# A change to a kernel

A Trainium2 kernel in raw Bass. Each change is traced through the code before it is run; then its result is given, and at the end why.

## The inputs

From the reference program:

~~~python
kernel_name = 'mk_xattn_ffn_d2_seqx_r4_f1dec4'
~~~

The reference program's inputs, by name, type and shape:

~~~text
x: float32 [4, 512, 512]
ctx_1024: float32 [4, 512, 256]
L0_xattn_Wq: float32 [128, 256]
L0_xattn_bq: float32 [128]
L0_xattn_Wk: float32 [128, 256]
L0_xattn_bk: float32 [128]
L0_ffn_gate_cp: float32 [8134]
L0_ffn_up_cp: float32 [8134]
L0_ffn_down_cp: float32 [8134]
L1_xattn_in_proj_w: float32 [512, 256]
L1_xattn_conv_w: float32 [512, 1, 4]
L1_xattn_conv_b: float32 [512]
L1_xattn_x_proj_w: float32 [48, 512]
L1_xattn_dt_proj_w: float32 [512, 16]
L1_xattn_dt_proj_b: float32 [512]
L1_xattn_A_log: float32 [512, 16]
L1_xattn_D: float32 [512]
L1_ffn_gate_kernel: float32 [512, 32]
L1_ffn_gate_proj: float32 [32, 512, 192]
L1_ffn_up_proj: float32 [32, 512, 192]
L1_ffn_down_proj: float32 [32, 192, 512]
~~~

## The kernel

This version passes the check below. Parts that the changes do not touch are left out, as marked.

~~~python
from contextlib import ExitStack
import numpy as np
import concourse.bass as bass
from concourse import mybir
ds = bass.ds
F32 = mybir.dt.float32
F32R = mybir.dt.float32r
F16 = mybir.dt.float16
U8, I32, U32 = mybir.dt.uint8, mybir.dt.int32, mybir.dt.uint32
ALU = mybir.AluOpType
ACT = mybir.ActivationFunctionType
AX = mybir.AxisListType.X
P = 128
NB, L, D = 4, 512, 512
DC = 256
KC = D // P
LT = L // P
NT = NB * LT
DK = 128
DI, NS, R, TAPS = 512, 16, 16, 4
INTER = 2048
NE, M, TOPK = 32, 192, 8
EPS = 1e-5
# ... lines 24 to 28 left out
NSEL = 3 * 2 * KC * 4
ROW = D + NE + 1
GUW, MR = 2 * M, M - P
UNROLL = 8
HALF = UNROLL // 2
AHEAD = UNROLL - 2
NTILE = -(-(NB * L * TOPK // P + NE - 1) // UNROLL) * UNROLL
NMETA = NTILE + UNROLL
NSTEP = NMETA + 2
PADS = 4
# ... lines 39 to 50 left out
def spline_constants():
# ... lines 52 to 70 left out
    powers = np.zeros((3, KC, 2, 4, KC, 2, P), np.float32)
    y = np.arange(P) * r
    for c in range(KC):
        for ab in range(2):
            for p in range(4):
# ... lines 76 to 78 left out
                powers[0, c, ab, p, c, ab] = high
                powers[1, c, ab, p, c, ab] = full - high
                powers[2, c, ab, p, c, ab] = high
    second = (i.reshape(-1, P) != ia[:, None]).T.astype(np.uint8)
    by_gate = second.reshape(P, NG, GW, KC).transpose(1, 0, 3, 2).reshape(NG, P, KC * GW)
    by_down = second.reshape(P, D, NG, 2).transpose(2, 0, 3, 1).reshape(NG, P, 2 * D)
    masks = np.concatenate([by_gate, by_down], 2)
    return (table.reshape(P, INTER).astype(np.float32), taps, select.reshape(P, NSEL), powers.reshape(NSEL, KC, 2, P), masks)
def build(nc, a):
    ctx = ExitStack()
    def dram(name, shape):
        return nc.dram_tensor(name, shape, F32).ap()
    dt_d, dtu_d, y0_d, y1_d = (dram(n, (NB, P, KC, L)) for n in ("dt_d", "dtu_d", "y0_d", "y1_d"))
    bc_d = dram("bc_d", (NB, 2 * NS, L))
    rows_d = dram("rows_d", (NB * L + PADS * P, ROW))
    coef_d = dram("coef_d", (NSEL, 3, INTER))
    with ctx:
        X = ctx.enter_context(nc.sbuf_tensor("X", [P, NT, D], F32))
# ... lines 97 to 124 stand in the diff
        wqT, wkT = sb("wqT", [P, 2, DK]), sb("wkT", [P, 2, DK])
        bq, bk = sb("bq", [P, 1]), sb("bk", [P, 1])
        inwT = sb("inwT", [P, 2, DI])
        convw, convb = sb("convw", [P, KC, TAPS]), sb("convb", [P, KC])
        xpT = sb("xpT", [P, KC, XP])
        dpT, dpb, Dp = sb("dpT", [XD, DI], F32R), sb("dpb", [P, KC]), sb("Dp", [P, KC])
# ... lines 131 to 138 stand in the diff
        xdbl, xbc = sb("xdbl", [XD, L], F32R), sb("xbc", [XP, L])
        pos, ex, one, ln = (sb(n, [P, KC, L]) for n in ("pos", "ex", "one", "ln"))
        dtv, dtu, du = (sb(n, [P, KC, L]) for n in ("dtv", "dtu", "du"))
        taps, table, select = sb("taps", [P, 3, INTER]), sb("table", [P, INTER]), sb("select", [P, NSEL])
        coef = sb("coef", [NSEL, 3, L], F32R)
        raw_dp, raw_pw = pos[0:XD, 0, :], dtu[0:NSEL, :, :].rearrange("p k l -> p (k l)")[:, 0:KC * 2 * P].rearrange("p (k h n) -> p k h n", k=KC, h=2)
        LOW = slice(2 * NSEL // 3, NSEL)
        ld_r, r_done, c_ps, c_hi, c_lo, coef_out = (sem(n) for n in ("ld_r", "r_done", "c_ps", "c_hi", "c_lo", "coef_out"))
        ld_in, ld_first, ld_x, ld_qk, ld_w, ld_ctx = (sem(n) for n in ("ld_in", "ld_first", "ld_x", "ld_qk", "ld_w", "ld_ctx"))
        qk_ps, qk_sb = sem("qk_ps"), sem("qk_sb")
        in_ps, conv_seed, conv_step, conv_done, u_done = (sem(n) for n in ("in_ps", "conv_seed", "conv_step", "conv_done", "u_done"))
        ln_step, ln_root, xn_done, xT_ps, xT_sb = (sem(n) for n in ("ln_step", "ln_root", "xn_done", "xT_ps", "xT_sb"))
        e_ps, row_max, att_exp, att_inv, att_done = (sem(n) for n in ("e_ps", "row_max", "att_exp", "att_inv", "att_done"))
        aT_ps, aT_act, aT_dve, o_ps, x1_done = (sem(n) for n in ("aT_ps", "aT_act", "aT_dve", "o_ps", "x1_done"))
        xd_ps, xd_hi, xd_lo, xd_sb, dt_ps, dt_abs, dt_pos = (sem(n) for n in ("xd_ps", "xd_hi", "xd_lo", "xd_sb", "dt_ps", "dt_abs", "dt_pos"))
        sp_exp, sp_one, sp_ln, sp_fix, dt_done = (sem(n) for n in ("sp_exp", "sp_one", "sp_ln", "sp_fix", "dt_done"))
        dtu_done, du_done, stored, negA_exp = (sem(n) for n in ("dtu_done", "du_done", "stored", "negA_exp"))
# ... lines 156 to 158 left out
        def _(sp):
            def load_ctx(b):
                sp.dma_start(ctxT[:, :, :], a["ctxT"][b]).then_inc(ld_ctx, 16)
            def load_x(b, loaded):
                sp.dma_start(X[:, b * LT:(b + 1) * LT, :], a["x"][b].rearrange("(t p) n -> p t n", p=P)).then_inc(loaded, 16)
# ... lines 164 to 174 left out
            for b in range(NB):
# ... lines 176 to 179 left out
                for wait, dst, src in ((xd_sb, bc_d[b], xbc[XD:XP, :]),
# ... lines 181 to 185 left out
                sp.dma_start(coef_d[:, :, b * L:(b + 1) * L], coef[:, :, :].bitcast(F32)).then_inc(coef_out, 16)
                sp.wait_ge(dtu_done, b + 1)
                sp.dma_start(dtu_d[b], dtu[:, :, :]).then_inc(stored, 16)
                if b == 1:
                    sp.wait_ge(coef_out, 16 * 2)
                    sp.dma_start(first_coef[:, :].bitcast(F32).rearrange("r (t w) -> r t w", t=2), coef_d[:, 0:2, 0:GW]).then_inc(ld_w, 16)
                    sp.dma_start(words[:, :], a["masks"][0]).then_inc(ld_w, 16)
# ... lines 193 to 258 left out
        def _(act):
            def prepare(function):
                act.activation(warm[:, :], convb[:, 0:1], function, scale=0.0)
            def root(b):
                act.wait_ge(ln_step, b * 5 + 3)
                act.activation(rstd[:, :], rstd[:, :], ACT.Sqrt).then_inc(ln_root, 1)
            def root_kept():
                act.wait_ge(ln_step, NB * 5 + 3)
                act.activation(kept[:, 0, 0:2 * LT], kept[:, 0, 0:2 * LT], ACT.Sqrt).then_inc(ln_root, 1)
            def normal(b):
# ... lines 269 to 271 left out
                for t in range(LT):
                    act.activation(xn[:, t, :], X[:, b * LT + t, :], ACT.Identity, bias=shift[:, t:t + 1], scale=rstd[:, t:t + 1]).then_inc(xn_done, 1)
            def silu(b, e):
                act.wait_ge(conv_done, b * 4 + e + 1)
                act.activation(u[:, e, :], conv[:, e, :], ACT.Silu, bias=convb[:, e:e + 1]).then_inc(u_done, 1)
            def turned(b, k):
                act.wait_ge(xT_ps, b * 4 + k + 1)
                act.activation(XT[:, k, :], bank[(6 + k) % 8][:, :], ACT.Copy).then_inc(xT_sb, 1)
            act.wait_ge(ld_in, 16 * 3)
            prepare(ACT.Sqrt)
            for b in range(NB):
                for e in range(KC):
# ... lines 284 to 287 left out
                    act.activation(conv[:, e, :], bank[2 + e][:, :], ACT.Copy, scale=convw[:, e, TAPS - 1:TAPS]).then_inc(conv_seed, 1)
# ... lines 289 to 292 left out
                act.activation(qT[:, :], bank[0][:, :], ACT.Identity, bias=bq[:, 0:1]).then_inc(qk_sb, 1)
# ... lines 294 to 298 left out
                act.activation(kT[:, :], bank[1][:, :], ACT.Identity, bias=bk[:, 0:1]).then_inc(qk_sb, 1)
# ... lines 300 to 340 left out
                for n in range(3):
                    act.wait_ge(c_ps, b * 3 + n + 1)
                    act.activation(coef[:, n, :], bank[2 + n][0:NSEL, :], ACT.Copy).then_inc(c_hi, 1)
# ... lines 344 to 350 left out
        def _(v):
            def ln_sums(b):
# ... lines 353 to 356 left out
                v.sem_inc(passed)
# ... lines 358 to 361 left out
                v.tensor_scalar(rstd[:, :], mv[:, 0:LT, 1], EPS, None, ALU.add).then_inc(ln_step, 1)
            def ln_scale(b):
                v.wait_ge(ln_root, b + 1)
                v.reciprocal(rstd[:, :], rstd[:, :]).then_inc(ln_step, 1)
                v.wait_ge(ln_step, b * 5 + 4)
                v.scalar_tensor_tensor(out=shift[:, :], in0=mv[:, 0:LT, 0], scalar=-1.0, in1=rstd[:, :], op0=ALU.mult, op1=ALU.mult).then_inc(ln_step, 1)
# ... lines 368 to 371 left out
            def kept_variance():
                v.wait_ge(ln_step, NB * 5 + 1)
                v.sem_inc(passed)
# ... lines 375 to 378 left out
                v.tensor_scalar(kept[:, 0, 0:2 * LT], mv[:, :, 1], EPS, None, ALU.add).then_inc(ln_step, 1)
            def kept_scale():
                v.wait_ge(ln_root, NB + 1)
                v.reciprocal(kept[:, 0, 0:2 * LT], kept[:, 0, 0:2 * LT]).then_inc(ln_step, 1)
# ... lines 383 to 385 left out
            for b in range(NB):
# ... lines 387 to 421 left out
                for m in range(4):
                    v.tensor_scalar(att[:, m, :], att[:, m, :], rinv[:, m:m + 1], None, ALU.mult).then_inc(att_done, 1)
# ... lines 424 to 429 left out
                for k in range(2, 4):
                    v.wait_ge(aT_ps, b * 4 + k + 1)
                    v.tensor_copy(attT[:, k, :], bank[2 + k][:, :]).then_inc(aT_dve, 1)
# ... lines 433 to 448 left out
                for n in range(3):
                    v.wait_ge(c_hi, b * 3 + n + 1)
                    v.tensor_tensor(coef[LOW, n, :], bank[2 + n][LOW, :], coef[LOW, n, :], ALU.subtract).then_inc(c_lo, 1)
                for t in range(LT):
# ... lines 453 to 456 left out
                    v.tensor_tensor(X[:, b * LT + t, :], bank[O_BANK[t]][:, :], X[:, b * LT + t, :], ALU.add).then_inc(x1_done, 1)
            kept_scale()
        @block.gpsimd
        def _(g):
# ... lines 461 to 466 left out
            g.dma_start(raw_pw[:, :, :, :], a["powers"]).then_inc(ld_r, 16)
# ... lines 468 to 483 left out
def ln_statistics(v, X, st, mv, rstd, stats, root, n):
    for t in range(NT):
        i = v.bn_stats(st[:, t, :], X[:, t, :])
    i.then_inc(stats, 1)
    v.wait_ge(stats, 4 * n + 1)
    for t in range(NT):
        i = v.bn_aggr(mv[:, t, :], st[:, t, :])
    i.then_inc(stats, 1)
    v.wait_ge(stats, 4 * n + 2)
    v.tensor_scalar(rstd[:, :], mv[:, :, 1], EPS, None, ALU.add).then_inc(stats, 1)
    v.wait_ge(root, n + 1)
    v.reciprocal(rstd[:, :], rstd[:, :]).then_inc(stats, 1)
    v.wait_ge(stats, 4 * n + 4)
def ln_root(act, rstd, stats, root, n):
    act.wait_ge(stats, 4 * n + 3)
    act.activation(rstd[:, :], rstd[:, :], ACT.Sqrt).then_inc(root, 1)
# ... lines 500 to 506 stand in the diff
        Yb, dA = [bank[4], bank[5]], [bank[6], bank[7]]
        Wg, Wu = ([[sb(f"W{n}_{h}{i}", [P, KC, GW], F32R) for h in ("hi", "lo")] for i in range(2)] for n in ("g", "u"))
        Wd = [sb(f"Wd{i}", [P, 2, D]) for i in range(2)]
        msk = words[:, :].bitcast(U8)
        NI, NBC, NR, NDU = 3, 3, 4, KC + 1
# ... lines 512 to 514 left out
        xn = [Wd[1][:, i, :] for i in range(2)]
        spare = dtu[:, NDU - 1, :]
        st, mv = (spare[:, n:n + w].rearrange("p (t s) -> p t s", t=NT) for n, w in ((0, 6 * NT), (6 * NT, 2 * NT)))
        rstd, shift = (spare[:, n * NT:(n + 1) * NT] for n in (8, 9))
        first_down = Wg[1][0][0:NSEL, 0:2, :].rearrange("p c i -> p (c i)")
        REST = range(2 * LT, NT)
        E = sb("E", [P, NR, KC, L])
        ld_bc = [sem(f"ld_bc{i}") for i in range(NBC)]
        ld_dtv = [sem(f"ld_dtv{c}") for c in range(KC)]
        ld_dtu, ld_msk, ld_coef = (sem(n) for n in ("ld_dtu", "ld_msk", "ld_coef"))
        a_ps, b_ps, sil_done, blended, first_done, used, y_ps, add_done = (
            sem(n) for n in ("a_ps", "b_ps", "sil_done", "blended", "first_done", "used", "y_ps", "add_done"))
        dA_done, dbu_done, s_done, prod_done = (sem(n) for n in ("dA_done", "dbu_done", "s_done", "prod_done"))
        last_done = sem("last_done")
        acc_done = [sem(f"acc_done{i}") for i in range(2)]
        stats, root, xn_done, tr, hT_first, hT_done = (sem(n) for n in ("stats", "root", "xn_done", "tr", "hT_first", "hT_done"))
        block = s.enter_context(nc.Block())
        NU = 6
        NJ = 8
# ... lines 534 to 537 left out
        for b in range(NB):
            for j in range(NJ):
                jobs.append(("gate_up", NJ * b + j, 0, 0))
                for pos in range(2):
                    if (j, pos) in unit_at and (b < NB - 1 or j < 4):
                        buf, unit = unit_at[(j, pos)]
                        jobs.append(("unit", NJ * b + j, pos, 2 * b + (1 if buf else 2)))
                jobs.append(("gate_up", NJ * b + j, 1, 0))
        unit_job = {(jj, pos): (n, g) for n, (kind, jj, pos, g) in enumerate(jobs) if kind == "unit" and n >= NU}
        chunk_job = {(jj, pos): n for n, (kind, jj, pos, g) in enumerate(jobs) if kind == "gate_up"}
# ... lines 548 to 550 left out
        def pair(n):
            return (n % 3 if n < NU else n % 2)
        def first_bank(n):
# ... lines 554 to 559 stand in the diff
        def units_ahead(n):
            return sum(kind == "unit" for kind, jj, pos, g in jobs[:n])
        def blends_ahead(n):
            return sum(kind == "unit" and (unit_of(jj, pos) if m >= NU else pos) < 4 for m, (kind, jj, pos, g) in enumerate(jobs[:n]))
        def unit_of(jj, pos):
            return unit_at[(jj % NJ, pos)][1]
# ... lines 566 to 582 left out
        def _(sp):
            def load_dtv(c):
                sp.dma_start(dtv[:, c, :], dt_d[0, :, c, :]).then_inc(ld_dtv[c], 16)
            def load_dtu(b, c):
                sp.dma_start(dtu[:, held_at(b, c), :], dtu_d[b, :, c, :]).then_inc(ld_dtu, 16)
            def load_gate_up(g):
                sp.dma_start(coef[:, :].bitcast(F32).rearrange("r (t w) -> r t w", t=2), coef_d[:, 0:2, g * GW:(g + 1) * GW]).then_inc(ld_coef, 16)
            def load_masks(g):
                sp.dma_start(words[:, :], a["masks"][g]).then_inc(ld_msk, 16)
# ... lines 592 to 607 left out
            sp.dma_start(first_down.bitcast(F32), coef_d[:, 2, 0:D]).then_inc(ld_coef, 16)
# ... lines 609 to 615 left out
            for op in range(NBC, 2 * STEPS):
# ... lines 617 to 623 left out
                if drives and n == 8 and b < NB - 1:
                    if b == 0:
                        sp.wait_ge(xn_done, NT)
                    load_dtu(b + 1, 0)
                group = s // 8 + 1
                if not drives and n % 8 == 0 and group < 2 * NB:
                    units = NU if s == 0 else unit_job[(s // 2 - 1, 1)][0] + 1
# ... lines 631 to 636 stand in the diff
                if n >= 3:
                    pe.wait_ge(used, n - 2 if n < NU + 2 else n - 1)
            def weights(n, unit, g):
# ... lines 640 to 642 left out
                for ab, ps, done in ((0, first_bank(n), a_ps), (1, second_bank(n), b_ps)):
                    if unit < 4:
                        for c in range(2):
                            mm = pe.matmul(ps[:, c * GW:(c + 1) * GW], powers[:, 2 * (unit % 2) + c, ab, :],
                                           coef[:, unit // 2 * GW:(unit // 2 + 1) * GW], start=True, stop=True)
                    else:
                        mm = pe.matmul(ps[:, :], powers[:, 2 * (g % 2) + unit - 4, ab, :], (coef[:, :] if g else first_down), start=True, stop=True)
                    mm.then_inc(done, 1)
            def gate_up(jj, ch):
                n, w, tb = chunk_job[(jj, ch)], jj // 4 % 2, jj % 4
                pair_free(n)
                for ps, W, done in ((first_bank(n), Wg[w], a_ps), (second_bank(n), Wu[w], b_ps)):
                    for k in range(KC):
                        hi, lo = (t[:, k, ch * P:(ch + 1) * P] for t in W)
# ... lines 657 to 661 left out
            def down(jj):
                w = jj // 4 % 2
                pe.wait_ge(used, chunk_job[(jj, 1)] + 1)
                for t in range(LT):
                    if 4 * jj + t >= 2:
                        pe.wait_ge(add_done, 4 * jj + t - 1)
# ... lines 668 to 684 left out
            for jj in range(NB * NJ):
# ... lines 686 to 704 left out
                if jj == 1 or jj == 2:
                    pe.wait_ge(add_done, 4 * jj)
# ... lines 707 to 712 left out
        def _(act):
            def load_dtv(b, c):
                act.wait_ge(dA_done, KC * (NS * b - 1) + c + 1)
                act.dma_start(dtv[:, c, :], dt_d[b, :, c, :]).then_inc(ld_dtv[c], 16)
            def load_down(g):
                act.dma_start(coef[:, :].bitcast(F32), coef_d[:, 2, g // 2 * D:(g // 2 + 1) * D]).then_inc(ld_coef, 16)
# ... lines 719 to 728 left out
            def silu(jj, ch):
                n = chunk_job[(jj, ch)]
                act.wait_ge(a_ps, n + 1)
                if 2 * jj + ch >= NI:
                    act.wait_ge(y_ps, 4 * (jj - 1 + ch))
                act.activation(chunk(jj, ch)[:, :], first_bank(n)[:, :], ACT.Silu).then_inc(sil_done, 1)
            def decay(s, c):
# ... lines 736 to 742 left out
                act.activation(dA[m % 2][:, :], dtv[:, c, :], ACT.Exp, scale=negA[:, c, n:n + 1]).then_inc(dA_done, 1)
# ... lines 744 to 754 left out
            def ln_root(tiles, n):
                act.wait_ge(stats, 5 * n + 3)
                q = slice(tiles[0], tiles[-1] + 1)
                act.activation(rstd[:, q], rstd[:, q], ACT.Sqrt).then_inc(root, 1)
            def turn_hi(t):
                act.wait_ge(tr, t + 1)
                act.activation(hT_hi[:, :, t * P:(t + 1) * P], Yb[t % 2][:, :].rearrange("p (k l) -> p k l", k=KC), ACT.Copy).then_inc(hT_first, 1)
            def normal(t):
                at, by = (shift, rstd) if t in REST else (kept[:, 1, :], kept[:, 0, :])
                act.activation(xn[t % 2], X[:, t, :], ACT.Identity, bias=at[:, t:t + 1], scale=by[:, t:t + 1]).then_inc(xn_done, 1)
# ... lines 765 to 797 left out
            act.wait_ge(stats, 5)
            normal(8)
            normal(9)
            for jj in range(1, NB * NJ):
# ... lines 802 to 811 left out
                if jj < NB * NJ - 1:
# ... lines 813 to 818 left out
                silu(jj, 1)
                if jj == NB * NJ - 1:
                    act.wait_ge(stats, 8)
                    act.activation(kept[:, 0, :], kept[:, 0, :], ACT.Sqrt).then_inc(root, 1)
                if jj == 1 or jj == 2:
                    for t in (4 * jj + 6, 4 * jj + 7):
# ... lines 825 to 830 stand in the diff
                m = msk[:, unit % 2 * 2 * GW:(unit % 2 + 1) * 2 * GW] if unit < 4 else msk[:, 4 * GW + (unit - 4) * D:4 * GW + (unit - 3) * D]
                if g:
                    v.wait_ge(ld_msk, 16 * g)
                v.wait_ge(b_ps, n + 1)
                if unit < 4:
                    v.wait_ge(a_ps, n + 1)
                    v.sem_inc(passed)
                    v.copy_predicated(first_bank(n)[:, :], m, second_bank(n)[:, :]).then_inc(blended, 1)
                else:
                    v.wait_ge(first_done, units_ahead(n) + 1)
                    v.sem_inc(passed)
# ... lines 842 to 846 left out
            def mult(jj, ch):
                n = chunk_job[(jj, ch)]
                v.wait_ge(sil_done, 2 * jj + ch + 1)
                v.wait_ge(b_ps, n + 1)
                v.tensor_tensor(chunk(jj, ch)[:, :], second_bank(n)[:, :], chunk(jj, ch)[:, :], ALU.mult).then_inc(used, 1)
            def add(jj, t):
                v.wait_ge(y_ps, 4 * jj + t + 1)
                x = X[:, jj % 4 * LT + t, :]
                v.tensor_tensor(x, Yb[t % 2][:, :], x, ALU.add).then_inc(add_done, 1)
# ... lines 856 to 882 left out
            def ln_sums(tiles, n):
                ln_first(tiles[LT:]).then_inc(stats, 1)
                v.wait_ge(stats, 5 * n + 1)
                for t in tiles:
                    i = v.bn_aggr(mv[:, t, :], st[:, t, :])
                i.then_inc(stats, 1)
                v.wait_ge(stats, 5 * n + 2)
                q = slice(tiles[0], tiles[-1] + 1)
                v.tensor_scalar(rstd[:, q], mv[:, q, 1], EPS, None, ALU.add).then_inc(stats, 1)
            def ln_scale(tiles, n):
                v.wait_ge(root, n + 1)
                q = slice(tiles[0], tiles[-1] + 1)
                v.reciprocal(rstd[:, q], rstd[:, q]).then_inc(stats, 1)
                v.wait_ge(stats, 5 * n + 4)
                v.scalar_tensor_tensor(out=shift[:, q], in0=mv[:, q, 0], scalar=-1.0, in1=rstd[:, q], op0=ALU.mult, op1=ALU.mult).then_inc(stats, 1)
            def turn_lo(t):
                v.wait_ge(hT_first, t + 1)
                v.tensor_tensor(hT_lo[:, :, t * P:(t + 1) * P], Yb[t % 2][:, :].rearrange("p (k l) -> p k l", k=KC),
                                hT_hi[:, :, t * P:(t + 1) * P], ALU.subtract).then_inc(hT_done, 1)
# ... lines 902 to 932 left out
            for jj in range(1, NB * NJ):
# ... lines 934 to 957 left out
                    turn_lo(4 * jj + 5)
                weigh_last(2 * jj + 1)
# ... lines 960 to 980 stand in the diff
                return t.rearrange("p (o l) -> p o l", o=1).broadcast_to([P, k, L])
            def drive(s):
# ... lines 983 to 987 left out
                for c, end, at in drive_pieces(s):
                    g.tensor_tensor(E[:, s % NR, c:end, :], dtu[:, at:at + end - c, :], spread(BC[op % NBC][:, :], end - c), ALU.mult).then_inc(dbu_done, 1)
# ... lines 990 to 994 left out
            def gather(s):
# ... lines 996 to 1000 left out
                if n == 1:
                    g.dma_start(y1_d[b], E[:, s % NR, :, :]).then_inc(acc_done[s % 2], 16)
                else:
                    g.dma_start((y0_d, y1_d)[n % 2][b], E[:, s % NR, :, :], accum_op=ALU.add).then_inc(acc_done[s % 2], 16)
            def join(b):
                for i in range(2):
                    g.wait_ge(acc_done[i], 16 * NS // 2 * (b + 1))
                g.dma_start(y0_d[b], y1_d[b], accum_op=ALU.add, max_dma_last_dim=4 * KC * L).then_inc(joined, 16)
            drive(0)
            drive(1)
            for s in range(STEPS):
# ... lines 1012 to 1014 left out
                gather(s)
                if s >= NS and s % NS == 3:
# ... lines 1017 to 1039 stand in the diff
        pad, tok, padm, tok_id = sb("pad", [P, D]), sb("tok", [P, 2, NT]), sb("padm", [P, NMETA]), sb("tok_id", [P, NT + PADS], I32)
        neg_tf, twice = sb("neg_tf", [P, NT * TOPK]), sb("twice", [P, NMETA])
        guess, part = sb("guess", [P, LT]), sb("part", [P, LT])
        iota_s, iota_t = sb("iota_s", [P, P], F16), sb("iota_t", [P, NSTEP], F16)
        lg, ex, pr, rest = (sb(n, [P, LT, NE]) for n in ("logit", "expo", "prob", "rest"))
        mx, sm, inv, tsum, tinv = (sb(n, [P, LT]) for n in ("mx", "sm", "inv", "tsum", "tinv"))
        top, top_place = sb("top", [P, LT, TOPK]), sb("top_place", [P, NT, TOPK])
        chosen, place = sb("chosen", [P, NT, NE], F16), sb("place", [P, NT, NE])
        need_i, need_s = sb("need_i", [P, NE], I32), sb("need_s", [P, NE], I32)
        need, ends, base = sb("need", [P, NE]), sb("ends", [P, NE]), sb("base", [P, NE])
        slot_i, slot_s, slot_t = (sb(n, [P, NT * TOPK], I32) for n in ("slot_i", "slot_s", "slot_t"))
        sf, tf = sb("sf", [P, NT * TOPK]), sb("tf", [P, NT * TOPK])
        hot_s = [sb(f"hot_s{i}", [P, TOPK, P], F16) for i in range(2)]
        HOT_V = 2
        padded = sb("padded", [P, NMETA])
        ends_c, need_c = sb("ends_c", [NE, 1]), sb("need_c", [NE, 1])
# ... lines 1056 to 1063 stand in the diff
            sem(n) for n in ("r_step", "r_in", "r_exp", "chosen_done", "share_done", "rank_ps"))
        row_out = [sem(f"row_out{i}") for i in range(2)]
        ends_done, endsT_ps, past_done, meta_ps, meta_sb, m_step, hot_done, hot_used, stored = (
            sem(n) for n in ("ends_done", "endsT_ps", "past_done", "meta_ps", "meta_sb", "m_step", "hot_done", "hot_used", "stored"))
        block = s.enter_context(nc.Block())
        out = a["out"]
        blank = pad[:, :].rearrange("p (o n) -> p o n", o=1).broadcast_to([P, PADS, D])
        consts = ((gk[:, :, :], "gk"), (before[:, :], "before"), (ones[:, :], "ones"), (ones_f[:, :], "ones_f"), (pad[:, :], "pad"), (tok[:, :, :], "tok"),
                  (padm[:, :], "padm"), (tok_id[:, :], "tok_id"), (iota_s[:, :], "iota_s"), (iota_t[:, :], "iota_t"), (tau, "tau"), (tau0, "tau0"))
# ... lines 1073 to 1079 stand in the diff
            def store_share(b):
                sp.wait_ge(share_done, b + 1)
                sp.wait_ge(ids_done, 1)
                sp.dma_start(rows_d[b * L:(b + 1) * L, D:ROW].rearrange("(t p) n -> p t n", p=P), share[:, LT * b:LT * b + LT, :]).then_inc(stored, 16)
# ... lines 1084 to 1099 stand in the diff
            sp.wait_ge(W.ld, LOADED)
            W.load(sp, 1, 1)
            sp.wait_ge(ld_c, 16 * len(consts))
            sp.dma_start(out[NB * L:NB * L + PADS * P, :].rearrange("(t p) n -> p t n", p=P), blank).then_inc(stored, 16)
# ... lines 1104 to 1108 left out
            sp.dma_start(rows_d[NB * L:NB * L + PADS * P, 0:D].rearrange("(t p) n -> p t n", p=P), blank).then_inc(stored, 16)
            sp.wait_ge(ids_done, 1)
            sp.dma_start(rows_d[NB * L:NB * L + PADS * P, D:ROW].rearrange("(t p) n -> p t n", p=P), share[:, NT:NT + PADS, :]).then_inc(stored, 16)
# ... lines 1112 to 1120 left out
            sp.wait_ge(W.ld, LOADED * LOAD_AHEAD)
        @block.gpsimd
        def _(g):
# ... lines 1124 to 1131 stand in the diff
            g.wait_ge(x2_done, LT + 1)
            g.tensor_tensor(W.slot(W.gu_lo, 0), W.slot(W.raw_gu, 0), W.slot(W.gu_hi, 0), ALU.subtract).then_inc(W.gu_split, 1)
            g.wait_ge(W.d_hi_done, 1)
            g.wait_ge(x2_done, 2 * LT + 1)
# ... lines 1136 to 1143 left out
            step(g.tensor_scalar(meta[:, EXPERT, :], ev, float(NE - 1), None, ALU.min))
# ... lines 1145 to 1157 left out
            step(g.tensor_scalar(meta[:, SPLITS, 0:NMETA - 1], f0[:, 1:NMETA], 0.0, None, ALU.add))
            step(g.tensor_scalar(meta[:, SPLITS, NMETA - 1:NMETA], f0[:, NMETA - 1:NMETA], 0.0, None, ALU.add))
            step(g.tensor_scalar(f0, ev, float(NE - 1), None, ALU.min))
            step(g.tensor_scalar(f1, dd, float(CODE_GU), None, ALU.mult))
            step(g.tensor_tensor(f0[:, 1:NMETA], f1[:, 0:NMETA - 1], f0[:, 1:NMETA], ALU.add))
            step(g.tensor_scalar(f1, f1, float(SECOND), None, ALU.mult))
            step(g.tensor_tensor(f0[:, 3:NMETA], f1[:, 0:NMETA - 3], f0[:, 3:NMETA], ALU.add))
# ... lines 1165 to 1167 left out
            step(g.tensor_tensor(rounds, rounds, first.broadcast_to([1, NTILE // UNROLL, UNROLL]), ALU.add))
            step(g.tensor_scalar(meta[:, CODE, :], f0, 0.0, None, ALU.add))
# ... lines 1170 to 1185 stand in the diff
                i.then_inc(ln_step, 1)
                v.wait_ge(ln_step, nl[0])
# ... lines 1188 to 1191 left out
            def closer():
                step(v.scalar_tensor_tensor(out=part[:, :], in0=guess[:, :], scalar=1.0, in1=guess[:, :], op0=ALU.mult, op1=ALU.mult))
                step(v.scalar_tensor_tensor(out=part[:, :], in0=part[:, :], scalar=-0.5, in1=rstd[:, :], op0=ALU.mult, op1=ALU.mult))
# ... lines 1195 to 1197 left out
            def add(b):
                for t in range(LT):
                    v.wait_ge(yT_ps, 4 * b + t + 1)
                    v.tensor_tensor(X[:, LT * b + t, :], bank[t][:, :], X[:, LT * b + t, :], ALU.add).then_inc(x2_done, 1)
            def variance(b):
                for t in range(LT):
                    v.wait_ge(x2_done, 4 * b + t + 1)
# ... lines 1205 to 1210 left out
                v.tensor_scalar(rstd2[:, q], mv2[:, q, 1], EPS, None, ALU.add).then_inc(ln_var, 1)
# ... lines 1212 to 1237 left out
                step(v.reciprocal(tinv[:, :], tsum[:, :]))
                v.tensor_tensor(share[:, q, 0:NE], rest[:, :, :], one(tinv), ALU.mult).then_inc(share_done, 1)
# ... lines 1240 to 1256 stand in the diff
            normal(0)
            variance(1)
            add(2)
            gate(3)
# ... lines 1261 to 1271 left out
            v.wait_ge(ld_c, 16 * len(consts))
# ... lines 1273 to 1313 left out
            v.wait_ge(hot_used, NT)
# ... lines 1315 to 1321 left out
        def _(act):
            def split(e):
                act.wait_ge(W.ld, LOADED * (e + 1))
                act.activation(W.slot(W.gu_hi, e), W.slot(W.raw_gu, e), ACT.Copy).then_inc(W.gu_hi_done, 1)
                W.split_down_hi(act, e, e).then_inc(W.d_hi_done, 1)
            def silu(b):
                for t in range(LT):
                    q = LT * b + t
                    at, by = (kept[:, 1, q:q + 1], kept[:, 0, q:q + 1]) if b < NB - 1 else (shift[:, t:t + 1], guess[:, t:t + 1])
                    act.activation(z[b][:, t, :], X[:, q, :], ACT.Silu, bias=at, scale=by).then_inc(z_done, 1)
# ... lines 1332 to 1335 left out
            def rows(b):
# ... lines 1337 to 1340 left out
                for t in range(LT):
                    q = LT * b + t
                    act.activation(row[b % 2][:, t, :], X[:, q, :], ACT.Identity, bias=shift2[:, q:q + 1], scale=rstd2[:, q:q + 1]).then_inc(row_done, 1)
# ... lines 1344 to 1352 left out
                    act.wait_ge(lg_ps, b)
                act.activation(lgT[:, :], bank[7 if b == 0 else b - 1][0:NE, :], ACT.Copy).then_inc(lgT_done, 1)
# ... lines 1355 to 1366 stand in the diff
            hidden(0)
            rows(1)
# ... lines 1369 to 1371 left out
            rows(2)
# ... lines 1373 to 1376 left out
            rows(3)
# ... lines 1378 to 1385 left out
            act.activation(ev, bank[2][0:1, 0:NMETA], ACT.Copy).then_inc(meta_sb, 1)
            act.activation(sc, bank[3][0:1, 0:NMETA], ACT.Copy).then_inc(meta_sb, 1)
# ... lines 1388 to 1396 left out
        def _(pe):
            def turn_y(b):
                if b:
                    pe.wait_ge(g_done, b)
                else:
                    pe.wait_ge(g0_done, 1)
                for t in range(LT):
                    if b:
                        pe.wait_ge(x2_done, LT * (b - 1) + t + 1)
                    for k in range(KC):
                        mm = pe.transpose(bank[t][:, k * P:(k + 1) * P], z[b][:, k, t * P:(t + 1) * P], ident[:, :])
                    mm.then_inc(yT_ps, 1)
# ... lines 1409 to 1418 left out
            def logits(b):
                pe.wait_ge(h_sb, LT * b + LT)
                if b:
                    pe.wait_ge(x2_done, NT)
# ... lines 1423 to 1450 left out
            pe.wait_ge(ld_c, 16 * len(consts))
# ... lines 1452 to 1468 left out
            pe.transpose(bank[1][0:NE, 0:P], need[:, :], ident[:, :]).then_inc(endsT_ps, 1)
            pe.wait_ge(past_done, 1)
            pe.matmul(bank[2][0:1, 0:NMETA], ones_f[0:NE, 0:1], past, start=True, stop=True)
            pe.matmul(bank[3][0:1, 0:NMETA], need_c[:, :], past, start=True, stop=True).then_inc(meta_ps, 1)
            pe.wait_ge(h_sb, NT)
# ... lines 1474 to 1480 left out
class Weights:
    def __init__(self, nc, ctx, a):
        sb, sem = mem(nc, ctx, "W")
        self.a = a
        self.raw_gu, self.raw_d = sb("raw_gu", [P, NRAW, KC * GUW]), sb("raw_d", [P, NRAW, 2 * D])
        self.gu_hi, self.gu_lo = (sb(f"gu_{h}", [P, NSLOT, KC * GUW], F32R) for h in ("hi", "lo"))
        self.d_hi, self.d_lo = (sb(f"d_{h}", [P, NSLOT, 2 * D], F32R) for h in ("hi", "lo"))
        self.ld, self.gu_hi_done, self.d_hi_done, self.gu_split, self.d_split, self.cleared = (sem(n) for n in ("ld", "gu_hi_done", "d_hi_done", "gu_split", "d_split", "cleared"))
    def clear(self, v, first):
        return v.memset(self.d_hi[0:P - MR, first:first + 2, D:2 * D].bitcast(F32), 0.0)
    def split_down_hi(self, act, raw, i):
        act.activation(self.d_hi[:, ds(i, 1), 0:D].rearrange("p o n -> p (o n)"), self.raw_d[:, ds(raw, 1), 0:D].rearrange("p o n -> p (o n)"), ACT.Copy)
        return act.activation(self.d_hi[P - MR:P, ds(i, 1), D:2 * D].rearrange("p o n -> p (o n)"),
                              self.raw_d[P - MR:P, ds(raw, 1), D:2 * D].rearrange("p o n -> p (o n)"), ACT.Copy)
# ... lines 1495 to 1497 left out
    def piece(self, sp, e, i, n):
        raw, name, half = (self.raw_gu, "wgu", KC * GUW // 2) if n < 2 else (self.raw_d, "wd", D)
        cols = slice(n % 2 * half, n % 2 * half + half)
        sp.dma_start(self.slot(raw, i)[:, cols], self.a[name][ds(e, 1), :, cols].rearrange("o p n -> p (o n)")).then_inc(self.ld, 16)
# ... lines 1502 to 1515 stand in the diff
        tokens, spans = sb("tokens", [P, NMETA]), sb("spans", [1, 6, NMETA])
        tokens_done, spans_ps, d_step, drains_done = (sem(n) for n in ("tokens_done", "spans_ps", "d_step", "drains_done"))
        pT, piT, pgu, py = bank[0], [bank[1], bank[7]], [bank[2], bank[3]], [bank[4], bank[5]]
        ld_rows = [sem(f"ld_rows{i}") for i in range(UNROLL)]
        added = [sem(f"added{i}") for i in range(4)]
        indexed = sem("indexed")
        xT_ps, xT_first, xT_sb, gu_ps, sil_done, inner_done, iT_ps, iT_first, iT_sb, y_ps, y_sb = (
            sem(n) for n in ("xT_ps", "xT_first", "xT_sb", "gu_ps", "sil_done", "inner_done", "iT_ps", "iT_first", "iT_sb", "y_ps", "y_sb"))
        block = s.enter_context(nc.Block())
        slot = W.slot
        def field(eng, f, tile, hi):
            return eng.value_load(meta[0:1, f, ds(tile, 1)], min_val=0, max_val=hi)
# ... lines 1528 to 1536 left out
        def _(sp):
# ... lines 1538 to 1540 left out
            with sp.Fori(0, NTILE // UNROLL) as q:
                with sp.If(field(sp, GO, q * UNROLL, 1) > 0):
                    fetch(sp, loads, LOADS, q * UNROLL)
                    to_load = [held(sp, r, 1) for r in loads]
                    for i in range(UNROLL):
                        t = q * UNROLL + i
                        with sp.If(to_load[i] > 0):
                            e = field(sp, EXPERT, t, NE - 1 - LOAD_AHEAD)
                            sp.wait_ge(W.gu_split, e + (LOAD_AHEAD - NRAW + 1))
                            sp.sem_inc(passed)
                            sp.wait_ge(W.d_split, e + (LOAD_AHEAD - NRAW + 1))
                            sp.sem_inc(passed)
                            raw = ring(sp, e, LOAD_AHEAD, NRAW)
                            for n in range(4):
                                sp.wait_ge(W.ld, (e + LOAD_AHEAD) * LOADED + 16 * n)
                                sp.sem_inc(passed)
                                W.piece(sp, e + LOAD_AHEAD, raw, n)
            more, fewer = (sp.value_load(meta[0:1, RLOADS, n:n + 1], min_val=16, max_val=16 * (NTILE // UNROLL + 1)) for n in (NMETA - 1, 0))
            for i in range(UNROLL):
                sp.wait_ge(ld_rows[i], more if i < AHEAD else fewer)
                sp.sem_inc(passed)
            sp.wait_ge(W.ld, LOADED * NE)
        @block.tensor
        def _(pe):
# ... lines 1565 to 1587 left out
            pe.matmul(bank[6][0:1, 0:NMETA], ident[:, P - 1:P], tokens[:, :], start=True, stop=True).then_inc(spans_ps, 1)
# ... lines 1589 to 1640 left out
        def _(act):
# ... lines 1642 to 1644 left out
            def silu(n, i):
                act.wait_ge(gu_ps, n + 1)
                act.activation(sil[i % 2][:, :], pgu[i % 2][:, 0:M], ACT.Silu).then_inc(sil_done, 1)
            def split_gate_up(e1):
                act.wait_ge(W.ld, (e1 + SPLIT_AHEAD) * LOADED)
                act.sem_inc(passed)
# ... lines 1651 to 1799 left out
def kernel(**inputs):
# ... lines 1801 to 1803 left out
    table, taps, select, powers, masks = spline_constants()
# ... lines 1805 to 1851 left out
~~~

## The check

Each version is built for the chip and then run in the instruction-level simulator with its race detector on. The run must end, and the outputs must be finite and agree with the reference within bounds. A version can fail by a data race, a semaphore race, a deadlock, NaN or inf, wrong values, a read of memory that it has not written, or a refusal by the build. The simulator fills memory that was never written with NaN and refuses most reads of bytes that still belong to an earlier tile. The race detector takes semaphore waits and drains, with what follows from them, as order. Queue order serves between TensorE's matmuls and transposes, except in the row-tile case below; on another engine it does not order a compute instruction's write after an earlier compute instruction's read, whatever the distance. It also counts as data races, when nothing orders them, two engines on one PSUM bank and 32-partition quadrant, reads included; two matmuls from different row tiles of one tiling mode into one bank and quadrant; and two Pool instructions in which different Q7 cores both read or both write the same 16 partitions, the cores being counted from each operand's start partition. A wait on an engine's compute instruction covers its earlier compute instructions. Most reads of SBUF or PSUM bytes last written under another tensor's name are refused, padding included.

## Change 1, to the kernel above

~~~diff
--- before.py
+++ after.py
@@ -97,28 +97,35 @@
         ident = ctx.enter_context(nc.sbuf_tensor("ident", [P, P], F32))
         negA = ctx.enter_context(nc.sbuf_tensor("negA", [P, KC, NS], F32))
         kept = ctx.enter_context(nc.sbuf_tensor("kept", [P, 2, NKEPT], F32))
+        last_st = ctx.enter_context(nc.sbuf_tensor("last_st", [P, LT, 6], F32))
+        with nc.sbuf_tensor("hT_hi", [P, KC, NB * L], F32R) as hT_hi:
+            pass
+        seam = ctx.enter_context(nc.sbuf_tensor("seam", [P, KC, NB * L], F32))
+        shared = [seam[:, k, :].rearrange("p (t l) -> p t l", t=LT) for k in range(KC)]
         bank = [ctx.enter_context(nc.psum_tensor(f"bank{i}", [P, 512], F32)) for i in range(8)]
         passed = ctx.enter_context(nc.semaphore("passed"))
         joined = ctx.enter_context(nc.semaphore("joined"))
+        z_done, g0_done = (ctx.enter_context(nc.semaphore(n)) for n in ("z_done", "g0_done"))
+        ld_y = [ctx.enter_context(nc.semaphore(f"ld_y{i}")) for i in range(2)]
         with ExitStack() as s:
             powers = s.enter_context(nc.sbuf_tensor("powers", [NSEL, KC, 2, P], F32R))
             coef = s.enter_context(nc.sbuf_tensor("coef", [NSEL, D], F32R))
             words = s.enter_context(nc.sbuf_tensor("masks", [P, GW + D // 2], I32))
-            block_a(nc, a, X, ident, negA, kept, bank, powers, coef, words, coef_d, dt_d, dtu_d, y0_d, bc_d, passed)
-            hT_hi, hT_lo = (s.enter_context(nc.sbuf_tensor(f"hT_{h}", [P, KC, NB * L], F32R)) for h in ("hi", "lo"))
-            block_b(nc, a, X, ident, negA, kept, bank, hT_hi, hT_lo, coef, words, powers, coef_d, dt_d, dtu_d, bc_d, y0_d, y1_d, passed, joined)
+            block_a(nc, a, X, ident, negA, kept, bank, shared, powers, coef, words, coef_d, dt_d, dtu_d, y0_d, bc_d, passed)
+            hT_lo = s.enter_context(nc.sbuf_tensor("hT_lo", [P, KC, NB * L], F32R))
+            block_b(nc, a, X, ident, negA, kept, last_st, bank, shared, hT_hi, hT_lo, coef, words, powers, coef_d, dt_d, dtu_d, bc_d, y0_d, y1_d, passed, joined, z_done, g0_done, ld_y)
         meta = ctx.enter_context(nc.sbuf_tensor("meta", [1, FIELDS, NMETA], I32))
         idx_all = ctx.enter_context(nc.sbuf_tensor("idx_all", [P, NMETA], I32))
         W = Weights(nc, ctx, a)
-        block_c(nc, a, X, ident, kept, bank, meta, idx_all, W, y0_d, y1_d, rows_d, joined)
-        block_d(nc, a, X, ident, bank, meta, idx_all, W, rows_d, passed)
+        block_c(nc, a, X, ident, kept, last_st, bank, shared, meta, idx_all, W, y0_d, rows_d, joined, z_done, g0_done, ld_y)
+        block_d(nc, a, X, ident, bank, seam, meta, idx_all, W, rows_d, passed)
 def mem(nc, s, block_name):
     def sb(name, shape, dt=F32):
         return s.enter_context(nc.sbuf_tensor(f"{block_name}_{name}", shape, dt))
     def sem(name):
         return s.enter_context(nc.semaphore(f"{block_name}_{name}"))
     return sb, sem
-def block_a(nc, a, X, ident, negA, kept, bank, powers, first_coef, words, coef_d, dt_d, dtu_d, y0_d, bc_d, passed):
+def block_a(nc, a, X, ident, negA, kept, bank, shared, powers, first_coef, words, coef_d, dt_d, dtu_d, y0_d, bc_d, passed):
     with ExitStack() as s:
         sb, sem = mem(nc, s, "A")
         ctxT = sb("ctxT", [P, 2, L])
@@ -131,8 +138,7 @@
         alog = sb("alog", [P, KC, NS])
         st, mv, rstd, shift = sb("st", [P, 2 * LT, 6]), sb("mv", [P, 2 * LT, 2]), sb("rstd", [P, 4]), sb("shift", [P, 4])
         warm = sb("warm", [P, 1])
-        xn, XT = sb("xn", [P, LT, D]), sb("XT", [P, KC, L])
-        att, attT = sb("att", [P, LT, L]), sb("attT", [P, KC, L])
+        xn, XT, att, attT = shared
         nmax, rsum, rinv = sb("nmax", [P, 4]), sb("rsum", [P, 4]), sb("rinv", [P, 4])
         qT, kT = sb("qT", [P, L]), sb("kT", [P, L])
         conv, u = sb("conv", [P, KC, L]), sb("u", [P, KC, L])
@@ -500,7 +506,7 @@
 def ln_tile(v, X, t, mv, rstd, out):
     mean, scale = (c.rearrange("p o -> p o") for c in (mv[:, ds(t, 1), 0], rstd[:, ds(t, 1)]))
     return v.tensor_scalar(out, X[:, ds(t, 1), :].rearrange("p o n -> p (o n)"), mean, scale, ALU.subtract, ALU.mult)
-def block_b(nc, a, X, ident, negA, kept, bank, hT_hi, hT_lo, coef, words, powers, coef_d, dt_d, dtu_d, bc_d, y0_d, y1_d, passed, joined):
+def block_b(nc, a, X, ident, negA, kept, last_st, bank, shared, hT_hi, hT_lo, coef, words, powers, coef_d, dt_d, dtu_d, bc_d, y0_d, y1_d, passed, joined, z_done, g0_done, ld_y):
     with ExitStack() as s:
         sb, sem = mem(nc, s, "B")
         A_, B_ = [bank[0], bank[2]], [bank[1], bank[3]]
@@ -554,6 +560,8 @@
             return (A_ + dA[:1])[pair(n)]
         def second_bank(n):
             return (B_ + dA[1:])[pair(n)]
+        LAST = chunk_job[(NB * NJ - 1, 1)]
+        z, y_in = shared[0:2], shared[2:4]
         EARLY = range(3 * LT)
         late = dtu[:, 1, :]
         late_st, late_mv = (late[:, n:n + w].rearrange("p (t s) -> p t s", t=3 * LT) for n, w in ((0, 18 * LT), (18 * LT, 6 * LT)))
@@ -631,6 +639,12 @@
                     sp.wait_ge(used, units)
                     load_gate_up(group)
                     load_masks(group)
+            sp.wait_ge(joined, 16 * 2)
+            sp.wait_ge(b_ps, LAST + 1)
+            for b in range(2):
+                sp.dma_start(y_in[b], y0_d[b]).then_inc(ld_y[b], 16)
+            for b in range(2):
+                sp.wait_ge(ld_y[b], 16)
         @block.tensor
         def _(pe):
             def pair_free(n):
@@ -825,6 +839,10 @@
                         turn_hi(t)
                         if t + 2 < NT:
                             normal(t + 2)
+            act.wait_ge(b_ps, LAST + 1)
+            act.wait_ge(stats, 10)
+            for q in range(2 * LT):
+                act.activation(z[q // LT][:, q % LT, :], X[:, q, :], ACT.Silu, bias=kept[:, 1, q:q + 1], scale=kept[:, 0, q:q + 1]).then_inc(z_done, 1)
         @block.vector
         def _(v):
             def blend(n, unit, g):
@@ -960,21 +978,28 @@
                 if jj > NB * NJ - 3:
                     late_sums(EARLY[(jj + 2 - NB * NJ) * LT:(jj + 3 - NB * NJ) * LT])
             late_sums(EARLY[2 * LT:]).then_inc(stats, 1)
+            mult(NB * NJ - 1, 1)
             v.wait_ge(stats, 6)
             for t in EARLY:
                 i = v.bn_aggr(late_mv[:, t, :], late_st[:, t, :])
             i.then_inc(stats, 1)
             v.wait_ge(stats, 7)
             v.tensor_scalar(kept[:, 0, :], late_mv[:, :, 1], EPS, None, ALU.add).then_inc(stats, 1)
-            mult(NB * NJ - 1, 1)
-            for t in range(2):
-                add(NB * NJ - 1, t)
+            def last_sums(t):
+                v.wait_ge(add_done, 4 * (NB * NJ - 1) + t + 1)
+                return v.bn_stats(last_st[:, t, :], X[:, NT - LT + t, :])
+            add(NB * NJ - 1, 0)
             v.wait_ge(root, 2)
             v.reciprocal(kept[:, 0, :], kept[:, 0, :]).then_inc(stats, 1)
             v.wait_ge(stats, 9)
             v.scalar_tensor_tensor(out=kept[:, 1, :], in0=late_mv[:, :, 0], scalar=-1.0, in1=kept[:, 0, :], op0=ALU.mult, op1=ALU.mult).then_inc(stats, 1)
-            for t in range(2, LT):
+            for t in range(1, LT):
                 add(NB * NJ - 1, t)
+                last_sums(t - 1)
+            last_sums(LT - 1)
+            v.wait_ge(z_done, LT)
+            v.wait_ge(ld_y[0], 16)
+            v.tensor_tensor(z[0], y_in[0], z[0], ALU.mult).then_inc(g0_done, 1)
         @block.gpsimd
         def _(g):
             def spread(t, k):
@@ -1017,23 +1042,24 @@
                     join(s // NS - 1)
             for i in range(2):
                 g.wait_ge(acc_done[i], 16 * (STEPS // 2))
+            g.dma_start(y0_d[NB - 1], y1_d[NB - 1], accum_op=ALU.add, max_dma_last_dim=4 * KC * L).then_inc(joined, 16)
             g.wait_ge(joined, 16 * (NB - 1))
-def block_c(nc, a, X, ident, kept, bank, meta, idx_all, W, y0_d, y1_d, rows_d, joined):
+def block_c(nc, a, X, ident, kept, last_st, bank, shared, meta, idx_all, W, y0_d, rows_d, joined, z_done, g0_done, ld_y):
     with ExitStack() as s:
         sb, sem = mem(nc, s, "C")
-        st, mv, rstd, shift = sb("st", [P, LT, 6]), sb("mv", [P, LT, 2]), sb("rstd", [P, LT]), sb("shift", [P, LT])
+        mv, rstd, shift = sb("mv", [P, LT, 2]), sb("rstd", [P, LT]), sb("shift", [P, LT])
         st2, mv2, rstd2, shift2 = sb("st2", [P, NT, 6]), sb("mv2", [P, NT, 2]), sb("rstd2", [P, NT]), sb("shift2", [P, NT])
         spare = [t[:, 2:4, :].rearrange("p s n -> p (s n)").bitcast(F32) for t in (W.gu_hi, W.gu_lo)]
         small = [t[:, 2:4, :].rearrange("p s n -> p (s n)").bitcast(F32) for t in (W.d_hi, W.d_lo)]
-        z = [sb(f"z{i}", [P, LT, L])[:, :, :] for i in range(2)] + [small[n].rearrange("p (t l) -> p t l", t=LT) for n in (1, 0)]
-        y = [t[:, 0:LT * L].rearrange("p (t l) -> p t l", t=LT) for t in spare]
+        z, row = shared[0:2], shared[2:4]
+        z = z + [small[n].rearrange("p (t l) -> p t l", t=LT) for n in (1, 0)]
+        y = row + [t[:, 0:LT * L].rearrange("p (t l) -> p t l", t=LT) for t in spare]
         HOT_END = LT * L + TOPK * NSTEP // 2
         hot_t = [t[:, LT * L:HOT_END].bitcast(F16).rearrange("p (k n) -> p k n", k=TOPK) for t in spare]
         tau, past = (spare[0][0:NE, HOT_END + n * NMETA:HOT_END + (n + 1) * NMETA] for n in range(2))
         tau0 = spare[1][0:1, HOT_END:HOT_END + NMETA]
         ev, sc, dd, f0, f1, i0, i1 = (small[0][0:1, n * NMETA:(n + 1) * NMETA] for n in range(7))
         i0, i1 = i0.bitcast(I32), i1.bitcast(I32)
-        row = [sb(f"row{i}", [P, LT, D]) for i in range(2)]
         share = sb("share", [P, NT + PADS, NE + 1])
         gk, hT = sb("gk", [P, KC, NE]), sb("hT", [P, LT, D])
         before, ones, ones_f = sb("before", [P, P], F16), sb("ones", [P, P], F16), sb("ones_f", [P, NE])
@@ -1056,8 +1082,8 @@
         lgT = sb("lgT", [NE, L])
         ids_done, lgT_done = sem("ids_done"), sem("lgT_done")
         slots_done, hot_a_done = sem("slots_done"), sem("hot_a_done")
-        ld_y, ld_c = [sem(f"ld_y{i}") for i in range(2)], sem("ld_c")
-        stats, z_done, g0_done, g_done, yT_ps, x2_done = (sem(n) for n in ("stats", "z_done", "g0_done", "g_done", "yT_ps", "x2_done"))
+        ld_c = sem("ld_c")
+        stats, g_done, yT_ps, x2_done = (sem(n) for n in ("stats", "g_done", "yT_ps", "x2_done"))
         ln_step, ln_var, ln_rooted, ln_done, row_done, h_ps, h_sb, lgT_ps, lg_ps = (
             sem(n) for n in ("ln_step", "ln_var", "ln_rooted", "ln_done", "row_done", "h_ps", "h_sb", "lgT_ps", "lg_ps"))
         r_step, r_in, r_exp, chosen_done, share_done, rank_ps = (
@@ -1073,7 +1099,7 @@
         @block.sync
         def _(sp):
             def load_y(b):
-                sp.dma_start(y[b % 2], y0_d[b]).then_inc(ld_y[b % 2], 16)
+                sp.dma_start(y[b], y0_d[b]).then_inc(ld_y[b % 2], 16)
             def store_rows(b):
                 sp.wait_ge(row_done, 4 * b + 4)
                 sp.dma_start(rows_d[b * L:(b + 1) * L, 0:D].rearrange("(t p) n -> p t n", p=P), row[b % 2][:, :, :]).then_inc(row_out[b % 2], 16)
@@ -1084,16 +1110,12 @@
             def store_x(b):
                 sp.wait_ge(x2_done, 4 * b + 4)
                 sp.dma_start(out[b * L:(b + 1) * L, :].rearrange("(t p) n -> p t n", p=P), X[:, b * LT:(b + 1) * LT, :]).then_inc(stored, 16)
-            load_y(0)
-            load_y(1)
+            load_y(2)
             W.load(sp, 0, 0)
+            sp.wait_ge(joined, 16 * NB)
+            load_y(3)
             for dst, name in consts:
                 sp.dma_start(dst, a[name]).then_inc(ld_c, 16)
-            sp.wait_ge(g0_done, 1)
-            load_y(2)
-            sp.wait_ge(g_done, 1)
-            sp.wait_ge(joined, 16 * NB)
-            load_y(3)
             store_x(0)
             store_x(1)
             store_rows(0)
@@ -1124,8 +1146,6 @@
             W.clear(g, 0).then_inc(W.cleared, 1)
             g.memset(share[:, NT:NT + PADS, :], 0.0).then_inc(m_step, 1)
             g.wait_ge(m_step, 1)
-            g.wait_ge(ld_y[0], 16)
-            g.dma_start(y0_d[NB - 1], y1_d[NB - 1], accum_op=ALU.add, max_dma_last_dim=4 * KC * L).then_inc(joined, 16)
             g.wait_ge(ld_c, 16 * len(consts))
             g.tensor_copy(share[:, :, NE:NE + 1].bitcast(I32), tok_id[:, :].rearrange("p (t o) -> p t o", o=1)).then_inc(ids_done, 1)
             g.wait_ge(W.gu_hi_done, 1)
@@ -1170,16 +1190,6 @@
             g.wait_ge(joined, 16 * NB)
         @block.vector
         def _(v):
-            for t in range(LT):
-                i = v.bn_stats(st[:, t, :], X[:, NT - LT + t, :])
-            i.then_inc(stats, 1)
-            v.wait_ge(stats, 1)
-            for t in range(LT):
-                i = v.bn_aggr(mv[:, t, :], st[:, t, :])
-            i.then_inc(stats, 1)
-            v.wait_ge(stats, 2)
-            v.tensor_scalar(rstd[:, :], mv[:, :, 1], EPS, None, ALU.add).then_inc(stats, 1)
-            v.wait_ge(stats, 3)
             nr, nl = [0], [0]
             def ln_next(i):
                 nl[0] += 1
@@ -1240,17 +1250,22 @@
             def gate(b):
                 v.wait_ge(z_done, 4 * b + 4)
                 v.wait_ge(ld_y[b % 2], 16 * (b // 2) + 16)
-                v.tensor_tensor(z[b], y[b % 2], z[b], ALU.mult).then_inc(g_done if b else g0_done, 1)
+                v.tensor_tensor(z[b], y[b], z[b], ALU.mult).then_inc(g_done, 1)
+            gate(1)
+            add(0)
+            for t in range(LT):
+                i = v.bn_aggr(mv[:, t, :], last_st[:, t, :])
+            i.then_inc(stats, 1)
+            v.wait_ge(stats, 1)
+            v.tensor_scalar(rstd[:, :], mv[:, :, 1], EPS, None, ALU.add).then_inc(stats, 1)
+            v.wait_ge(stats, 2)
             seed = guess[:, :].bitcast(I32)
             step(v.tensor_scalar(seed, rstd[:, :].bitcast(I32), 1, None, ALU.logical_shift_right))
             step(v.tensor_scalar(seed, seed, -1.0, RSQRT_SEED, ALU.mult, ALU.add))
             closer()
             closer()
-            gate(0)
             closer()
             v.scalar_tensor_tensor(out=shift[:, :], in0=mv[:, :, 0], scalar=-1.0, in1=guess[:, :], op0=ALU.mult, op1=ALU.mult).then_inc(stats, 1)
-            gate(1)
-            add(0)
             variance(0)
             add(1)
             gate(2)
@@ -1355,12 +1370,10 @@
             def expo(b):
                 act.wait_ge(r_in, b + 1)
                 act.activation(ex[:, :, :], lg[:, :, :], ACT.Exp).then_inc(r_exp, 1)
-            silu(0)
-            silu(1)
             silu(2)
-            act.wait_ge(stats, 4)
+            split(0)
+            act.wait_ge(stats, 3)
             silu(3)
-            split(0)
             sqrt(0)
             rows(0)
             sqrt(1)
@@ -1502,14 +1515,15 @@
     def load(self, sp, e, i):
         for n in range(4):
             self.piece(sp, e, i, n)
-def block_d(nc, a, X, ident, bank, meta, idx_all, W, rows_d, passed):
+def block_d(nc, a, X, ident, bank, floor, meta, idx_all, W, rows_d, passed):
     with ExitStack() as s:
         sb, sem = mem(nc, s, "D")
-        rows_all = sb("rows", [P, UNROLL * ROW])
+        flat = floor[:, :, :].rearrange("p k l -> p (k l)")
+        rows_all = flat[:, 0:UNROLL * ROW]
         rows = [rows_all[:, i * ROW:(i + 1) * ROW] for i in range(UNROLL)]
         source = [sb(f"source{i}", [P, HALF], I32) for i in range(2)]
         xT_hi, xT_lo = ([sb(f"xT_{h}{i}", [P, KC * P], F32R) for i in range(2)] for h in ("hi", "lo"))
-        sil, inner = [sb(f"sil{i}", [P, M]) for i in range(2)], [sb(f"inner{i}", [P, 2 * P]) for i in range(2)]
+        sil, inner = ([flat[:, at + i * n:at + (i + 1) * n] for i in range(2)] for at, n in ((UNROLL * ROW, M), (UNROLL * ROW + 2 * M, 2 * P)))
         iT_hi, iT_lo = ([sb(f"iT_{h}{i}", [P, 2 * P], F32R) for i in range(2)] for h in ("hi", "lo"))
         ysb = sb("y", [P, UNROLL, D])
         first_counts = sb("first_counts", [1, 4])
~~~

### Trace

1. Hunks in order.
- `build`: adds `last_st`; opens and closes `hT_hi`, then allocates `seam` [P,4,2048] with four views `shared`; makes `z_done`, `g0_done` and `ld_y` global.
- Block A: `xn, XT, att, attT` become the four views.
- Block B, sync: waits `joined` 32 and `b_ps` LAST+1, then loads `y_in`.
- Block B, scalar: eight SiLU writes to `z`.
- Block B, vector: `mult` earlier, `last_sums`, gate 0.
- Block B, gpsimd: the fourth join moves in ahead of `g.wait_ge(joined, 16 * (NB - 1))`.
- Block C: `z`, `row`, `y` over `seam`; loads only batches 2 and 3; statistics come from `last_st`; `stats` thresholds renumbered.
- Block D: `rows_all`, `sil`, `inner` become slices of `seam`.

2. Space. `seam` is 4*2048*4 = 32768 bytes. Block A drops four 8192-byte tensors, so it is level, plus 96 for `last_st`. Block B had `hT_hi` at 32768, again level, plus 96 for `last_st`. Block C drops two z and two row tensors (32768) and `st` (96), level. Block D drops 17440+1536+2048 = 21024 and gains 32864. Its own tensors are now 16384+32+8192+4096+16+672+4032 = 33424. Block C's own tensors come to about 33290, and its many 4-, 16- and 340-byte tensors lose about 230 more to rounding if slots round to 32 bytes, against about 50 in D. D therefore stands roughly level with C, whose total did not change. No overflow shows.

3. Do the views fit in D? 8*545 = 4360, then 2*192 = 384, then 2*256 = 512; the end is 5256, below 8192. Offsets 4360 and 4744 do not overlap. In bounds.

4. Aliasing of `hT_hi` and `seam`. Block A writes and reads under `seam`. Block B writes `hT_hi` in `turn_hi`, and `turn_lo` and the gate/up matmuls read it. Does the new `z` write in B hit live `hT_hi`? The last reader is job LAST, `chunk_job[(31,1)]`. `b_ps` rises once per job, on the last matmul of the second half, so LAST+1 follows every TensorE read. The vector reads in `turn_lo` precede those matmuls through `hT_done`. Both scalar and sync wait on that value. `down` reads the chunks, not hT. Ordered.

5. Block B tail on vector and scalar. `stats`: late sums 6, aggregate 7, epsilon 8, reciprocal 9, shift 10. Scalar waits 8, takes the root (`root` 2), then waits 10 before SiLU. The moved `mult(31,1)` needs `sil_done` 64, issued by scalar before its wait on 8, so no cycle appears. X tiles 0 to 7 were added for jj 28 and 29, ahead of `stats` 10 on vector. `last_sums(t)` waits `add_done` 124+t+1; for t = 0 and t = 3 that is the tile's own add. Gate 0 waits `z_done` 4 and `ld_y[0]` 16. Sound.

6. Block C counts. `gate(1)` waits `z_done` 8 and `ld_y[1]` 16, both reached in B, where sync waits for each load. `gate(2)` wants 12 and 32, `gate(3)` 16 and 32; SiLU 2 and 3 and `load_y(2)`, `load_y(3)` supply them. `stats` is 1, 2, 3, and scalar waits 3 before `silu(3)`. Does `rows(1)` overwrite `y[1]` before `gate(1)` reads it? The variance work that feeds the roots follows `gate(1)` on vector, and a wait on it covers `gate(1)`. Closed.

7. The `joined` semaphore. The passing code issues joins 0, 1, 2 at s = 19, 35, 51, each `.then_inc(joined, 16)`, and waits for 48, the full total then issued. The fourth came in block C, after that wait. Now the end of gpsimd reads: wait `acc_done`, fourth DMA `.then_inc(joined, 16)`, then `g.wait_ge(joined, 16 * (NB - 1))`. Which increments can meet 48? Four DMAs carry 64 between them. `join` waits only on `acc_done`, which counts gathers and not joins, so join 2 need not be complete when the fourth is issued. DMA completion is not FIFO: the Trainium skill's DMA page states that two DMAs in flight on one semaphore can fill each other's count, and that nothing orders DMAs across engines. Joins 0 and 1 in full, part of join 2 and part of join 3 can reach 48.

8. The sync wait has the same form. `sp.wait_ge(joined, 16 * 2)` is meant for joins 0 and 1. Sync gets there after all its step loads, when s is near 60, so join 2 (s = 51) is already issued and join 3 may be. Is join 1 complete before join 2 is issued? Printed lines between them show `gather` and `join`; `join` has no wait on `joined`, and the `if` has only the call. Left-out lines in `gather` and `drive` are not guessed at. As printed, joins 0 and 2 can give 32 while join 1 is unfinished. The load of `y0_d[1]` would then also be unordered with join 1's accumulate.

9. Contrast within the same kernel: in block D expert weight pieces wait `W.ld` at each 16 before the next piece, and `coef_out` 32 is awaited before batch 2's increment is issued by the same queue. Those partial thresholds are unambiguous; the two on `joined` are not. In block C, `sp.wait_ge(joined, 16 * NB)` is the full total and is sound, but `load_y(2)` precedes it.

10. Weighing. Space, aliasing, bounds, operands and the vector and scalar counts close. What remains is `joined`: partial thresholds 32 and 48 over four unordered DMA increments, present on every schedule as a missing order even if the timing is kind. The ambiguous wait comes before the data race it would expose on `y0_d[1]`. The forecast is a semaphore race, with a data race on `y0_d` as the second candidate.

Verdict before the run: it fails with a semaphore race (chance of passing: 23 in 100).

### Result

The version passed the check. It also gave the right result on a Trainium2 chip.

## Why change 1 passed

A near version read memory that it had not written, or went out of bounds:

~~~text
RuntimeError: Attempt to read data for sbuf tensor seam_c (id: 81) accessed memory that's potentially conflicting with
  - seam_b (line 116, 
~~~

From that version to this one (the hunks that bear on the fault; 5 others are left out):

~~~diff
--- before.py
+++ after.py
@@ -102,4 +99,8 @@
         kept = ctx.enter_context(nc.sbuf_tensor("kept", [P, 2, NKEPT], F32))
         last_st = ctx.enter_context(nc.sbuf_tensor("last_st", [P, LT, 6], F32))
+        with nc.sbuf_tensor("hT_hi", [P, KC, NB * L], F32R) as hT_hi:
+            pass
+        seam = ctx.enter_context(nc.sbuf_tensor("seam", [P, KC, NB * L], F32))
+        shared = [seam[:, k, :].rearrange("p (t l) -> p t l", t=LT) for k in range(KC)]
         bank = [ctx.enter_context(nc.psum_tensor(f"bank{i}", [P, 512], F32)) for i in range(8)]
         passed = ctx.enter_context(nc.semaphore("passed"))
@@ -111,16 +112,11 @@
             coef = s.enter_context(nc.sbuf_tensor("coef", [NSEL, D], F32R))
             words = s.enter_context(nc.sbuf_tensor("masks", [P, GW + D // 2], I32))
-            block_a(nc, a, X, ident, negA, kept, bank, powers, coef, words, coef_d, dt_d, dtu_d, y0_d, bc_d, passed)
-            with nc.sbuf_tensor("hT_hi", [P, KC, NB * L], F32R) as hT_hi:
-                pass
-            shared = s.enter_context(nc.sbuf_tensor("seam_b", [P, KC, NB * L], F32))
+            block_a(nc, a, X, ident, negA, kept, bank, shared, powers, coef, words, coef_d, dt_d, dtu_d, y0_d, bc_d, passed)
             hT_lo = s.enter_context(nc.sbuf_tensor("hT_lo", [P, KC, NB * L], F32R))
-            block_b(nc, a, X, ident, negA, kept, last_st, bank, quarters(shared), hT_hi, hT_lo, coef, words, powers, coef_d, dt_d, dtu_d, bc_d, y0_d, y1_d, passed, joined, z_done, g0_done, ld_y)
+            block_b(nc, a, X, ident, negA, kept, last_st, bank, shared, hT_hi, hT_lo, coef, words, powers, coef_d, dt_d, dtu_d, bc_d, y0_d, y1_d, passed, joined, z_done, g0_done, ld_y)
         meta = ctx.enter_context(nc.sbuf_tensor("meta", [1, FIELDS, NMETA], I32))
         idx_all = ctx.enter_context(nc.sbuf_tensor("idx_all", [P, NMETA], I32))
-        lead = ctx.enter_context(nc.sbuf_tensor("lead", [P, SEAM_LEAD], F32))
-        seam = ctx.enter_context(nc.sbuf_tensor("seam_c", [P, KC, NB * L], F32))
         W = Weights(nc, ctx, a)
-        block_c(nc, a, X, ident, kept, last_st, bank, quarters(seam), lead, meta, idx_all, W, y0_d, rows_d, joined, z_done, g0_done, ld_y)
+        block_c(nc, a, X, ident, kept, last_st, bank, shared, meta, idx_all, W, y0_d, rows_d, joined, z_done, g0_done, ld_y)
         block_d(nc, a, X, ident, bank, seam, meta, idx_all, W, rows_d, passed)
 def mem(nc, s, block_name):
~~~

The easiest place to break was the handover across the block boundary. Block B fills `z, y_in = shared[0:2], shared[2:4]`, by the SiLU writes, gate 0 and the `y0_d` loads. Block C then reads those bytes as `z, row = shared[0:2], shared[2:4]`, for example in `gate(1)` and `turn_y(0)`.

What keeps this right is one allocation in `build`, `seam = ctx.enter_context(nc.sbuf_tensor("seam", ...))`, with `shared` cut from it once and passed to blocks A, B and C, and `seam` itself passed to block D. Writer and reader use one tensor name. The near version wrote under `seam_b` and read under `seam_c`. The printed part of its message names those two, and the check's rule refuses most reads of bytes last written under another name. Which block C read came first is not printed.

`hT_hi` is opened and closed just before `seam`, so the two likely share an address. The late writes follow the last TensorE use through `b_ps` at `LAST + 1`, and every seam byte that block C takes over is rewritten under `seam` first.

The pass shows that the checker accepts the `joined` waits for 32 and 48. What orders joins 1, 2 and 3 is not worked out here, so that reason stays open. The chip run gave the right result, which shows no harm there but proves no order.

The trace in hindsight. Steps 7 and 8 went wrong. They took "`join` waits only on `acc_done`" as proof that `g.wait_ge(joined, 16 * (NB - 1))` and `sp.wait_ge(joined, 16 * 2)` were ambiguous, and step 10 made a missing order "on every schedule" of it. The skill page's warning on two DMAs sharing a semaphore is real, but it applies only if nothing else orders them, and that was assumed.

The printed passing kernel argued for caution. `join(b)` waits `16 * NS // 2 * (b + 1)` on each `acc_done` at s = 19, after gathers 16 to 19 have been issued on those semaphores. That threshold has the same form, and it passed. It does not prove the order, but it forbids certainty. The passing version keeps both `joined` thresholds, and neither was reported.

Step 4 settled timing between `hT_hi` and `seam`, but not the name under which block C's inherited bytes were last written. Step 6 counted semaphores for `gate(1)` and passed over that too.

To carry over. When data stays in SBUF across a block boundary, check that the last writer and the first reader use the same tensor name, not merely the same address. Before calling a partial DMA threshold a race, compare it with thresholds of the same form that already pass, and keep the confidence low if the order between the DMAs is not printed.
